# A change to a kernel

A Trainium2 kernel in raw Bass. Each change is traced through the code before it is run; then its result is given, and at the end why.

## The inputs

The reference program's inputs, by name, type and shape:

~~~text
x: float32 [32, 64, 512]
ctx_4096: float32 [32, 64, 512]
g_xattn: float32 [1]
g_ffn: float32 [1]
L0_xattn_Wq: float32 [4096, 512]
L0_xattn_Wk: float32 [1024, 512]
L0_xattn_Wv: float32 [1024, 512]
L0_xattn_Wd: float32 [512, 4096]
L0_ffn_qweight: int32 [512, 384]
L0_ffn_weight_scale: float32 [512, 1]
L0_ffn_weight_zero_point: float32 [512, 1]
L0_ffn_bias: float32 [512]
~~~

## The kernel

This version passes the check below. Parts that the changes do not touch are left out, as marked.

~~~python
from contextlib import ExitStack
import concourse.bass as bass
from concourse import mybir
F32 = mybir.dt.float32
F16 = mybir.dt.float16
I32 = mybir.dt.int32
ALU = mybir.AluOpType
ACT = mybir.ActivationFunctionType
AX = mybir.AxisListType
P = 128
B, S, D = 32, 64, 512
HEADS, GROUPS, DK = 32, 8, 128
HPG = HEADS // GROUPS
KC = D // P
TOKENS = B * S
BT = 512
BLOCKS = TOKENS // BT
TILES = BT // P
BPB = BT // S
PAIRS = HPG // 2
HI, LO = 0, 1
# ... lines 22 to 27 stand in the diff
Q_SCALE = 2.0 ** -15
K_SCALE = 2.0 ** -20
P_SCALE = 2.0 ** 10
AV_SCALE = 2.0 ** -10
SCORE_UNSCALE = 1.0 / (XN_SCALE * W_SCALE * Q_SCALE * W_SCALE * W_SCALE * K_SCALE) * DK ** -0.5
Y_UNSCALE = 1.0 / (W_SCALE * W_SCALE * K_SCALE * W_SCALE)
MASKED = -3.0e38
EXPONENT = 0x7F800000
RSQRT_MAGIC = 0x5F3759DF
def build(nc, x, ctxT, wqT, wkT, wvT, wdT, g_x, g_f, qw, w_scale, w_zero, bias, out):
    with ExitStack() as stack:
        def sb(name, shape, dt=F32):
            return stack.enter_context(nc.sbuf_tensor(name, shape, dt))
        def bank(name):
            return stack.enter_context(nc.psum_tensor(name, [P, BT], F32))
# ... lines 43 to 45 left out
        xT = sb("xT", [P, 2, KC, TOKENS], F16)
        cT = sb("cT", [P, 2, KC, TOKENS], F16)
        raw_q = sb("raw_q", [P, HPG, KC, DK])
        raw_k = sb("raw_k", [P, KC, DK])
        raw_v = sb("raw_v", [P, KC, DK])
        raw_d = sb("raw_d", [P, HPG, D])
        wq = sb("wq", [P, 2, HPG, KC, DK], F16)
        wk = sb("wk", [P, 2, KC, DK], F16)
        wv = sb("wv", [P, 2, KC, DK], F16)
# ... lines 55 to 65 left out
        ff_raw = shared[:, 0:1536].bitcast(I32).rearrange("p (c n) -> p c n", c=3)
        ff_w = shared[:, 1536:2560].bitcast(F16).rearrange("p (j n) -> p j n", j=4)
        ff_rows = shared[:, 2560:4096].rearrange("p (r n) -> p r n", r=3)
        ZERO_ROW, SCALE_ROW, BIAS_ROW = range(3)
        xn = sb("xn", [P, SLOTS, D])
        xh = sb("xh", [P, SLOTS, 2, D], F16)
        xs = [raw_q[:, i, :, :].rearrange("p k n -> p (k n)") for i in range(HPG)]
        ident = sb("ident", [P, P], F16)
# ... lines 74 to 86 left out
        w_mul = sb("w_mul", [P, 4])
# ... lines 88 to 107 left out
        py = [bank("py0"), bank("py1")]
        av = [bank("av0"), bank("av1")]
        ps = bank("ps")
        pp = bank("pp")
# ... lines 112 to 118 left out
        wd_ld = sem("wd_ld")
        ff_ld = sem("ff_ld")
# ... lines 121 to 132 left out
        w_inv_ok = sem("w_inv_ok")
        w_mul_ok = sem("w_mul_ok")
# ... lines 135 to 137 left out
        wq_hi, wq_lo = sem("wq_hi"), sem("wq_lo")
# ... lines 139 to 141 left out
        c_max_ok, c_red_ok, c_grd_ok, c_pow_ok, c_inv_ok, c_mul_ok = [
            sem(s) for s in ("c_max_ok", "c_red_ok", "c_grd_ok", "c_pow_ok", "c_inv_ok", "c_mul_ok")]
        c_hi, c_scaled, c_lo = sem("c_hi"), sem("c_scaled"), sem("c_lo")
        bn_ok = sem("bn_ok")
        mv_ok = sem("mv_ok")
        seed_ok = sem("seed_ok")
        rs_ok = sem("rs_ok")
        xn_ok = sem("xn_ok")
        x_hi, x_lo = sem("x_hi"), sem("x_lo")
        xT_mm = sem("xT_mm")
        xT_ok = sem("xT_ok")
# ... lines 153 to 167 left out
        ffw_int, ffw_ok = sem("ffw_int"), sem("ffw_ok")
# ... lines 169 to 185 left out
        def scales(g):
            return g + 3
# ... lines 188 to 197 left out
        def _(sp):
# ... lines 199 to 201 left out
            def load_ctx(tb):
                wait(sp, c_scaled, KC * (tb - 1))
                wait(sp, c_lo, KC * (tb - 1))
                sp.dma_start(c_raw[:, tb % 2, :], ctxT[tb]).then_inc(c_ld[tb], 16)
            def load_q(g):
                sp.dma_start(raw_q[:, :, :, :], wqT[g].rearrange("p (h k n) -> p h k n", h=HPG, k=KC)).then_inc(wq_ld, 16)
            def load_kv(g):
                sp.dma_start(raw_k[:, :, :], wkT[g].rearrange("p (k n) -> p k n", k=KC)).then_inc(wkv_ld, 16)
                sp.dma_start(raw_v[:, :, :], wvT[g].rearrange("p (k n) -> p k n", k=KC)).then_inc(wkv_ld, 16)
            def load_d(g):
                sp.dma_start(raw_d[:, :, :], wdT[g].rearrange("p (h n) -> p h n", h=HPG)).then_inc(wd_ld, 16)
# ... lines 213 to 221 left out
            for h in range(HPG):
                sp.dma_start(raw_q[:, h, :, :],
                             wqT[0][:, h * D:(h + 1) * D].rearrange("p (k n) -> p k n", k=KC)).then_inc(wq0_ld[h], 16)
# ... lines 225 to 236 left out
            def step(g, tb, first, last):
                _, tbm, m = following(g, tb)
                if not last and tb == 0:
                    sp.wait_ge(wq_hi, 4 * (g + 1))
# ... lines 241 to 250 left out
                if last and tb == 0:
                    sp.wait_ge(c_scaled, BLOCKS)
                    sp.wait_ge(c_lo, 4 * BLOCKS)
                    sp.dma_start(ff_raw, qw.rearrange("c p n -> p c n")).then_inc(ff_ld, 16)
                    sp.dma_start(ff_rows[:, ZERO_ROW, :], w_zero.partition_broadcast(P)).then_inc(ff_ld, 16)
                    sp.dma_start(ff_rows[:, SCALE_ROW, :], w_scale.partition_broadcast(P)).then_inc(ff_ld, 16)
                    sp.dma_start(ff_rows[:, BIAS_ROW, :], bias.partition_broadcast(P)).then_inc(ff_ld, 16)
# ... lines 258 to 273 left out
        def _(pool):
            pool.memset(ident[:, :], 0.0).then_inc(const_0, 1)
# ... lines 276 to 284 left out
            def reduce_ctx(tb):
                pool.wait_ge(c_max_ok, tb + 1)
                pool.partition_all_reduce(c_all[:, tb:tb + 1], c_max[:, tb:tb + 1], P,
                                          bass.bass_isa.ReduceOp.max).then_inc(c_red_ok, 1)
# ... lines 289 to 293 left out
            def ctx_lo(tb, chunks=range(KC)):
                for kc in chunks:
                    pool.wait_ge(c_scaled, KC * tb + kc + 1)
                    pool.tensor_tensor(cT[:, LO, kc, toks(tb)], c_raw[:, tb % 2, kc * BT:(kc + 1) * BT],
                                       cT[:, HI, kc, toks(tb)], ALU.subtract).then_inc(c_lo, 1)
            def ln_lo(t):
                pool.wait_ge(x_hi, t + 1)
                pool.tensor_tensor(xh[:, t % SLOTS, LO, :], xn[:, t % SLOTS, :], xh[:, t % SLOTS, HI, :],
                                   ALU.subtract).then_inc(x_lo, 1)
            def ln_rstd(call):
                pool.wait_ge(seed_ok, 4 * (call + 1))
                count = 12 * call
                def chained(ins):
                    nonlocal count
                    count += 1
                    ins.then_inc(rs_ok, 1)
                    pool.wait_ge(rs_ok, count)
                for i in range(3):
                    y = rs[:, i, :]
                    chained(pool.tensor_tensor(rs_t[:, :], y, y, ALU.mult))
                    chained(pool.tensor_tensor(rs_t[:, :], rs_t[:, :], half_var[:, :], ALU.mult))
                    chained(pool.tensor_scalar(rs_t[:, :], rs_t[:, :], 1.5, 1.0 if i < 2 else XN_SCALE,
                                               ALU.add, ALU.mult))
                    chained(pool.tensor_tensor(rs[:, i + 1, :] if i < 2 else rstd[:, :], rs_t[:, :], y, ALU.mult))
# ... lines 318 to 327 left out
            ln_rstd(0)
            reduce_w(1, slice(0, 1))
            pool.wait_ge(w_red_ok, 1)
            for t in range(2):
                ln_lo(t)
            ln_rstd(1)
            reduce_ctx(0)
            pool.wait_ge(c_red_ok, 1)
            reduce_w(3, slice(1, 3))
            pool.wait_ge(w_red_ok, 2)
            ctx_lo(0, (0, 1))
            ln_lo(TILES)
            ln_lo(TILES + 1)
            ctx_lo(0, (2, 3))
            ln_lo(TILES + 2)
# ... lines 343 to 374 stand in the diff
                        residual(t)
                        if tb > 1:
                            ffn_add(t - TILES)
            groups(pool, step)
            ln_rstd(2 * BLOCKS - 1)
            for t in range((BLOCKS - 1) * TILES, BLOCKS * TILES):
# ... lines 381 to 385 left out
        def _(act):
            def split_ctx(tb, chunks=range(KC)):
                if 0 in chunks:
                    act.wait_ge(c_ld[tb], 16)
                    act.wait_ge(c_mul_ok, tb + 1)
                for kc in chunks:
                    part = c_raw[:, tb % 2, kc * BT:(kc + 1) * BT]
                    act.activation(cT[:, HI, kc, toks(tb)], part, ACT.Copy, scale=c_mul[:, tb:tb + 1]).then_inc(c_hi, 1)
                    act.activation(part, part, ACT.Copy, scale=c_mul[:, tb:tb + 1]).then_inc(c_scaled, 1)
            def split_wq(g, h):
                if h == 0:
                    act.wait_ge(w_mul_ok, scales(g) if not isinstance(g, int) or g > 0 else 1)
                act.activation(wq[:, HI, h, :, :], raw_q[:, h, :, :], ACT.Copy,
                               scale=w_mul[:, 0:1]).then_inc(wq_hi, 1)
            def split_wk(g, count):
                act.wait_ge(w_mul_ok, count)
                act.activation(wk[:, HI, :, :], raw_k[:, :, :], ACT.Copy, scale=w_mul[:, 1:2]).then_inc(wk_hi, 1)
            def split_wv(g):
                act.activation(wv[:, HI, :, :], raw_v[:, :, :], ACT.Copy, scale=w_mul[:, 2:3]).then_inc(wv_hi, 1)
            def split_wd(g):
                wait(act, y_mm, 16 * g)
                for h in range(HPG):
                    act.activation(wd[:, HI, h, :], raw_d[:, h, :], ACT.Copy, scale=w_mul[:, 3:4]).then_inc(wd_hi, 1)
            def q_part(m, h):
                act.wait_ge(q_mm, 4 * m + h + 1)
                act.activation(q[:, HI, :, h, :], pa[h % 2][:, :].rearrange("p (b s) -> p b s", b=BPB), ACT.Copy,
                               scale=Q_SCALE).then_inc(q_hi, 1)
            def k_part(m):
                act.wait_ge(k_mm, m + 1)
                act.activation(k[:, HI, :], pa[0][:, :], ACT.Copy, scale=K_SCALE).then_inc(k_hi, 1)
# ... lines 416 to 420 left out
            def ln_hi(t, summed):
                act.wait_ge(xn_ok, t + 1)
                wait(act, xT_mm, t - SLOTS + 1)
                act.activation(xh[:, t % SLOTS, HI, :], xn[:, t % SLOTS, :], ACT.Copy,
                               accum_out=x_sum[:, t - BLOCKS * TILES:t - BLOCKS * TILES + 1] if summed else None).then_inc(x_hi, 1)
            def ln_out(t):
                act.wait_ge(xT_mm, t + 1)
                at = t % (BLOCKS * TILES) * P
                act.copy(xT[:, :, :, at:at + P],
                         av[t % 2][:, :].bitcast(F16).rearrange("p (c k n) -> p c k n", c=2, k=KC)).then_inc(xT_ok, 1)
# ... lines 431 to 433 left out
            def p_part(n, p):
                act.wait_ge(norm_ok, 2 * n + p + 1)
                act.copy(pr[:, p, :, HI, :], sc[:, p, :, :]).then_inc(p_hi, 1)
            def p_transposed(n, p):
                act.wait_ge(pT_mm, 2 * n + p + 1)
                act.copy(pT[:, :, 2 * p:2 * p + 2, :],
                         pp[:, :].bitcast(F16).rearrange("p (b e s) -> p b e s", b=BPB, e=2)).then_inc(pT_ok, 1)
            def av_part(n, j):
                act.wait_ge(av_mm, 4 * n + j + 1)
                for bb in range(2):
                    at = (2 * j + bb) * S
                    last = act.activation(att[:, HI, :, at:at + S],
                                          av[j % 2][:, bb * 256:(bb + 1) * 256].rearrange("p (h s) -> p h s", h=HPG),
                                          ACT.Copy, scale=AV_SCALE)
                last.then_inc(av_hi, 1)
            for t in range(SLOTS):
# ... lines 450 to 458 stand in the diff
            split_ctx(0, (0, 1))
            q_part(0, 1)
            split_wk(0, 2)
            split_wv(0)
            ln_hi(TILES, False)
            ln_hi(TILES + 1, False)
            q_part(0, 2)
            split_ctx(0, (2, 3))
            ln_hi(TILES + 2, False)
            q_part(0, 3)
            ln_out(TILES)
            ln_out(TILES + 1)
# ... lines 471 to 483 stand in the diff
                ahead = not (last and tb == BLOCKS - 1)
                reweigh = tb == 2 and not last
                ln = ln_tiles(tb, first, last)
# ... lines 487 to 523 stand in the diff
                    v_part(m, tbm % 2)
                av_part(n, 2)
                if reweigh:
                    for h in range(HPG):
# ... lines 528 to 534 stand in the diff
            groups(act, step)
            t0 = (2 * BLOCKS - 1) * TILES
            for t in range(SLOTS):
                ln_hi(t0 + t, True)
            ln_out(t0)
            ln_hi(t0 + SLOTS, True)
            for t in range(1, TILES):
                ln_out(t0 + t)
        @block.vector
        def _(dve):
            def power_of_two(raw, guarded, pow2, inverse, factor, cols, red_ok, grd_ok, pow_ok, inv_ok_, mul_ok, count):
# ... lines 546 to 548 left out
                dve.tensor_scalar(pow2[:, cols].bitcast(I32), guarded[:, cols].bitcast(I32), EXPONENT, None,
                                  ALU.bitwise_and).then_inc(pow_ok, 1)
# ... lines 551 to 553 left out
                dve.tensor_scalar(factor[:, cols], inverse[:, cols], W_SCALE, None, ALU.mult).then_inc(mul_ok, 1)
            def ctx_max(tb):
                dve.wait_ge(c_ld[tb], 16)
                dve.tensor_reduce(c_max[:, tb:tb + 1], c_raw[:, tb % 2, :], AX.X, ALU.max,
                                  apply_absolute_value=True).then_inc(c_max_ok, 1)
            def ctx_scale(tb):
                power_of_two(c_all, c_grd, c_pow, c_inv, c_mul, slice(tb, tb + 1),
                             c_red_ok, c_grd_ok, c_pow_ok, c_inv_ok, c_mul_ok, tb + 1)
            def weight_max(g, which):
# ... lines 563 to 566 left out
                for i, raw in enumerate((raw_q[:, :, :, :].rearrange("p h k n -> p (h k n)"),
# ... lines 568 to 572 left out
                    if i == 3:
                        dve.wait_ge(wd_ld, 16 * (g + 1))
# ... lines 575 to 586 left out
            def weight_products(g, count):
                for i in range(2):
                    dve.tensor_tensor(w_prod[:, i:i + 1], w_pow[:, 2 * i:2 * i + 1], w_pow[:, 2 * i + 1:2 * i + 2],
                                      ALU.mult).then_inc(w_prod_ok, 1)
                dve.wait_ge(w_mul_ok, count)
            def unscale(g, cols, count):
# ... lines 593 to 596 left out
                dve.tensor_scalar(f_score[:, cols], c_pow[:, cols], w_now[:, 0:1], SCORE_UNSCALE,
                                  ALU.mult, ALU.mult).then_inc(f_ok, 1)
                wait(dve, y_ok, 16 * g)
                dve.tensor_scalar(f_y[:, cols], c_pow[:, cols], w_now[:, 1:2], tgy[:, 0:1],
                                  ALU.mult, ALU.mult).then_inc(f_ok, 1)
                dve.wait_ge(f_ok, count)
            def lo_part(out, in0, scale, hi, done):
                dve.scalar_tensor_tensor(out=out, in0=in0, scalar=scale, in1=hi,
                                         op0=ALU.mult, op1=ALU.subtract).then_inc(done, 1)
            def split_wq(g, h):
                dve.wait_ge(wq_hi, 4 * g + h + 1)
                lo_part(wq[:, LO, h, :, :], raw_q[:, h, :, :], w_mul[:, 0:1], wq[:, HI, h, :, :], wq_lo)
# ... lines 609 to 614 left out
            def split_wd(g):
                for h in range(HPG):
                    dve.wait_ge(wd_hi, 4 * g + h + 1)
                    lo_part(wd[:, LO, h, :], raw_d[:, h, :], w_mul[:, 3:4], wd[:, HI, h, :], wd_lo)
            def q_part(m, h):
                dve.wait_ge(q_hi, 4 * m + h + 1)
                lo_part(q[:, LO, :, h, :], pa[h % 2][:, :].rearrange("p (b s) -> p b s", b=BPB), Q_SCALE,
                        q[:, HI, :, h, :], q_lo)
            def k_part(m):
                dve.wait_ge(k_hi, m + 1)
                lo_part(k[:, LO, :], pa[0][:, :], K_SCALE, k[:, HI, :], k_lo)
# ... lines 626 to 629 left out
            def scores(n, tb, p):
                dve.wait_ge(s_mm, 2 * n + p + 1)
                dve.scalar_tensor_tensor(out=sc[:, p, :, :], in0=ps[:, :].rearrange("p (b s) -> p b s", b=BPB),
                                         scalar=f_score[:, tb:tb + 1], in1=mask[:, :, :].to_broadcast([P, BPB, S]),
                                         op0=ALU.mult, op1=ALU.add).then_inc(s_masked, 1)
# ... lines 635 to 640 left out
            def normalise(n, p):
                dve.wait_ge(exp_ok, 2 * n + p + 1)
                dve.tensor_reduce(row_sum[:, p, :], sc[:, p, :, :], AX.X, ALU.add).then_inc(sum_ok, 1)
                dve.wait_ge(sum_ok, 2 * n + p + 1)
                dve.reciprocal(row_inv[:, p, :], row_sum[:, p, :]).then_inc(inv_ok, 1)
                dve.wait_ge(inv_ok, 2 * n + p + 1)
                dve.scalar_tensor_tensor(out=sc[:, p, :, :], in0=sc[:, p, :, :], scalar=P_SCALE,
                                         in1=row_inv[:, p, :].unsqueeze(2).to_broadcast([P, BPB, S]),
                                         op0=ALU.mult, op1=ALU.mult).then_inc(norm_ok, 1)
# ... lines 650 to 653 left out
            def av_part(n, j):
                dve.wait_ge(av_hi, 4 * n + j + 1)
                for bb in range(2):
                    at = (2 * j + bb) * S
                    last = dve.scalar_tensor_tensor(
# ... lines 659 to 662 left out
            def y_part(n, tb, j):
                dve.wait_ge(y_mm, 4 * n + j + 1)
                t = tb * TILES + j
                dve.scalar_tensor_tensor(out=xacc[:, t, :], in0=py[j % 2][:, :], scalar=f_y[:, tb:tb + 1],
                                         in1=xacc[:, t, :], op0=ALU.mult, op1=ALU.add).then_inc(y_ok, 1)
            def ln_bn(tb, t, second):
                if second:
                    dve.wait_ge(y_ok, 4 * (BLOCKS * (GROUPS - 1) + tb) + t + 1)
                elif tb == 0:
                    dve.wait_ge(x0_ld[t], 16)
                else:
                    dve.wait_ge(x_ld[tb], 16)
                dve.bn_stats(bn[:, t, :], xacc[:, tb * TILES + t, :]).then_inc(bn_ok, 1)
            def ln_stats(tb, second):
                call = tb + (BLOCKS if second else 0)
                for t in range(TILES):
                    dve.wait_ge(bn_ok, TILES * call + t + 1)
                    dve.bn_aggr(mv[:, t, :], bn[:, t, :]).then_inc(mv_ok, 1)
                dve.wait_ge(mv_ok, TILES * (call + 1))
                dve.tensor_scalar(var_e[:, :], mv[:, :, 1], LN_EPS, None, ALU.add).then_inc(seed_ok, 1)
                dve.tensor_scalar(half_var[:, :], mv[:, :, 1], LN_EPS, -0.5, ALU.add, ALU.mult).then_inc(seed_ok, 1)
                dve.wait_ge(seed_ok, 4 * call + 2)
                dve.tensor_scalar(rs_bits[:, :], var_e[:, :].bitcast(I32), 1, None,
                                  ALU.logical_shift_right).then_inc(seed_ok, 1)
                dve.wait_ge(seed_ok, 4 * call + 3)
                dve.tensor_scalar(rs[:, 0, :].bitcast(I32), rs_bits[:, :], -1.0, float(RSQRT_MAGIC),
                                  ALU.mult, ALU.add).then_inc(seed_ok, 1)
            def ln_norm(t):
                dve.wait_ge(rs_ok, 12 * (t // TILES + 1))
                wait(dve, x_lo, t - SLOTS + 1)
                at = t % TILES
                dve.tensor_scalar(xn[:, t % SLOTS, :], xacc[:, t % (BLOCKS * TILES), :], mv[:, at, 0:1],
                                  rstd[:, at:at + 1], ALU.subtract, ALU.mult).then_inc(xn_ok, 1)
            def ln_lo(t):
                dve.wait_ge(x_hi, t + 1)
                dve.wait_ge(x_lo, t)
# ... lines 699 to 711 stand in the diff
                                  ALU.mult).then_inc(row_ok, 1)
                dve.wait_ge(row_ok, 1)
                dve.scalar_tensor_tensor(out=ff_rows[:, ZERO_ROW, :], in0=ff_rows[:, ZERO_ROW, :], scalar=-1.0,
                                         in1=ff_rows[:, SCALE_ROW, :], op0=ALU.mult, op1=ALU.mult).then_inc(row_ok, 1)
                dve.wait_ge(row_ok, 3)
            def ffn_zero(t):
                dve.wait_ge(xb_ok, t + 1)
                dve.wait_ge(x_hi, BLOCKS * TILES + t + 1)
                dve.scalar_tensor_tensor(out=xacc[:, t, :], in0=ff_rows[:, ZERO_ROW, :], scalar=x_sum[:, t:t + 1],
                                         in1=xacc[:, t, :], op0=ALU.mult, op1=ALU.add).then_inc(xr_ok, 1)
            def ffn_scaled(t):
                wait(dve, out_pool, t - HPG + 1)
                dve.wait_ge(f_mm, t + 1)
                dve.tensor_tensor(xs[t % HPG], ffn_bank(t)[:, :], ff_rows[:, SCALE_ROW, :], ALU.mult).then_inc(f_scaled, 1)
            for t in range(TILES):
                ln_bn(0, t, False)
            ln_stats(0, False)
            first_wq_max()
# ... lines 730 to 735 stand in the diff
            split_wq(0, 0)
            for t in range(TILES):
                ln_bn(1, t, False)
            ln_stats(1, False)
            ctx_max(0)
            split_wq(0, 1)
            split_wq(0, 2)
            ctx_scale(0)
            weight_max(0, (1, 2))
            q_part(0, 0)
            split_wq(0, 3)
            weight_scale(0, slice(1, 3), 2)
            q_part(0, 1)
            ln_norm(TILES)
            ln_norm(TILES + 1)
            split_wk(0)
            ln_norm(TILES + 2)
            q_part(0, 2)
# ... lines 754 to 770 stand in the diff
            def step(g, tb, first, last):
                n = 4 * g + tb
                gm, tbm, m = following(g, tb)
                ahead = not (last and tb == BLOCKS - 1)
                reweigh = tb == 2 and not last
                ln = ln_tiles(tb, first, last)
                final = last and tb == BLOCKS - 1
                if first:
                    if tb == 0:
                        dve.wait_ge(const_ok, 3)
                    unscale(g, slice(tb, tb + 1), 2 * (tb + 1))
# ... lines 782 to 806 stand in the diff
                p_part(n, 1)
                if reweigh:
                    weight_scale(g + 1, slice(0, 4), scales(g + 1))
                    weight_products(g + 1, scales(g + 1))
                if last and tb == 2:
                    for t in range(TILES):
# ... lines 813 to 838 stand in the diff
                        weight_max(g + 1, ((0,), (1, 2), (3,), ())[j])
                    if reweigh:
                        if j < 2:
                            split_wq(g + 1, 2 * j)
                            split_wq(g + 1, 2 * j + 1)
# ... lines 844 to 857 stand in the diff
            ffn_scaled(t0 - TILES + 1)
            for t in range(SLOTS):
                ln_norm(BLOCKS * TILES + t0 + t)
            ln_lo(BLOCKS * TILES + t0)
            ln_norm(BLOCKS * TILES + t0 + SLOTS)
            ffn_scaled(t0 - TILES + 2)
            ln_lo(BLOCKS * TILES + t0 + 1)
            ffn_scaled(t0 - TILES + 3)
            ln_lo(BLOCKS * TILES + t0 + 2)
            ffn_zero(t0)
            ln_lo(BLOCKS * TILES + t0 + 3)
            for t in range(t0, t0 + TILES):
                if t > t0:
                    ffn_zero(t)
                ffn_scaled(t)
# ... lines 873 to 877 left out
        def _(pe):
# ... lines 879 to 887 left out
            def q_unit(gm, tbm, m, h, in_first):
                pe.wait_ge(wq_hi, 4 * gm + h + 1)
                pe.wait_ge(wq_lo, 4 * gm + h + 1)
                if h == 0:
                    if in_first:
                        pe.wait_ge(xT_ok, TILES * (tbm + 1))
                    wait(pe, k_hi, m)
                    wait(pe, k_lo, m)
                elif h == 1:
                    wait(pe, v_hi, m)
                    wait(pe, v_lo, m)
                else:
                    pe.wait_ge(q_hi, 4 * m + h - 1)
                    pe.wait_ge(q_lo, 4 * m + h - 1)
                product(pa[h % 2][:, :], lambda a, i: wq[:, a, h, i, :], lambda b, i: xT[:, b, i, toks(tbm)],
                        KC).then_inc(q_mm, 1)
            def k_unit(gm, tbm, m, in_first):
                pe.wait_ge(wk_hi, gm + 1)
                pe.wait_ge(wk_lo, gm + 1)
                pe.wait_ge(q_hi, 4 * m + 3)
                pe.wait_ge(q_lo, 4 * m + 3)
                def chunk(i):
                    if in_first:
                        pe.wait_ge(c_hi, KC * tbm + i + 1)
                        pe.wait_ge(c_lo, KC * tbm + i + 1)
                product(pa[0][:, :], lambda a, i: wk[:, a, i, :], lambda b, i: cT[:, b, i, toks(tbm)],
                        KC, chunk).then_inc(k_mm, 1)
            def v_unit(gm, tbm, m, tiles):
                if 0 in tiles:
                    pe.wait_ge(wv_hi, gm + 1)
                    pe.wait_ge(wv_lo, gm + 1)
# ... lines 919 to 971 left out
            def ln_transpose(t, av_before):
                pe.wait_ge(x_hi, t + 1)
                pe.wait_ge(x_lo, t + 1)
                wait(pe, xT_ok, t - 1)
                wait(pe, av_hi, av_before)
                wait(pe, av_lo, av_before)
                bank16 = av[t % 2][:, :].bitcast(F16)
                for c in (HI, LO):
                    for i in range(KC):
                        if t < BLOCKS * TILES:
                            part = xh[:, t % SLOTS, c, i * P:(i + 1) * P]
                        else:
                            part = xh[:, t % SLOTS, c, :].rearrange("p (i j) -> p j i", j=KC)[:, i, :]
                        at = (c * KC + i) * P
                        last = pe.transpose(bank16[:, at:at + P], part, ident[:, :])
                last.then_inc(xT_mm, 1)
            def ffn_unit(t, n):
                if t == 0:
                    pe.wait_ge(ffw_ok, 4)
                pe.wait_ge(xT_ok, BLOCKS * TILES + t + 1)
                if t == 0:
                    pe.wait_ge(y_ok, 4 * n)
                if t == TILES:
                    pe.wait_ge(k_hi, n + 1)
                    pe.wait_ge(k_lo, n + 1)
                    pe.wait_ge(v_hi, n + 1)
                    pe.wait_ge(v_lo, n + 1)
                wait(pe, f_scaled, t - 1)
                for i in range(KC):
                    for a in (HI, LO):
                        last = pe.matmul(ffn_bank(t)[:, :], xT[:, a, i, t * P:(t + 1) * P], ff_w[:, i, :],
# ... lines 1003 to 1008 stand in the diff
                q_unit(0, 0, 0, h, True)
            k_unit(0, 0, 0, True)
            ln_transpose(TILES, 0)
            ln_transpose(TILES + 1, 0)
            v_unit(0, 0, 0, range(TILES))
            ln_transpose(TILES + 2, 0)
            ln_transpose(TILES + 3, 0)
            def step(g, tb, first, last):
                n = 4 * g + tb
                gm, tbm, m = following(g, tb)
                ahead = not (last and tb == BLOCKS - 1)
                in_first = first and tbm > 0
                ln = ln_tiles(tb, first, last)
                final = last and tb == BLOCKS - 1
# ... lines 1023 to 1061 stand in the diff
                if ahead:
                    v_unit(gm, tbm, m, range(TILES // 2, TILES))
                if last and tb == 2:
                    pe.wait_ge(f_scaled, TILES)
                y_unit(g, n, 0)
                av_unit(n, tb % 2, 2)
                y_unit(g, n, 1)
# ... lines 1069 to 1080 stand in the diff
    import concourse.bacc as bacc
    from concourse.bass_utils import run_bass_kernel_spmd
    a = {name: np.asarray(v) for name, v in inputs.items()}
    laid = {
        "x": a["x"].reshape(BLOCKS * TILES, P, D),
        "ctxT": a["ctx_4096"].reshape(BLOCKS, BT, KC, P).transpose(0, 3, 2, 1).reshape(BLOCKS, P, KC * BT),
        "wqT": a["L0_xattn_Wq"].reshape(GROUPS, HPG, DK, KC, P).transpose(0, 4, 1, 3, 2).reshape(GROUPS, P, HPG * KC * DK),
        "wkT": a["L0_xattn_Wk"].reshape(GROUPS, DK, KC, P).transpose(0, 3, 2, 1).reshape(GROUPS, P, KC * DK),
        "wvT": a["L0_xattn_Wv"].reshape(GROUPS, DK, KC, P).transpose(0, 3, 2, 1).reshape(GROUPS, P, KC * DK),
# ... lines 1090 to 1105 left out
~~~

## The check

Each version is built for the chip and then run in the instruction-level simulator with its race detector on. The run must end, and the outputs must be finite and agree with the reference within bounds. A version can fail by a data race, a semaphore race, a deadlock, NaN or inf, wrong values, a read of memory that it has not written, or a refusal by the build. The simulator fills memory that was never written with NaN and refuses most reads of bytes that still belong to an earlier tile. The race detector takes semaphore waits and drains, with what follows from them, as order. Queue order serves between TensorE's matmuls and transposes, except in the row-tile case below; on another engine it does not order a compute instruction's write after an earlier compute instruction's read, whatever the distance. It also counts as data races, when nothing orders them, two engines on one PSUM bank and 32-partition quadrant, reads included; two matmuls from different row tiles of one tiling mode into one bank and quadrant; and two Pool instructions in which different Q7 cores both read or both write the same 16 partitions, the cores being counted from each operand's start partition. A wait on an engine's compute instruction covers its earlier compute instructions. Most reads of SBUF or PSUM bytes last written under another tensor's name are refused, padding included.

## Change 1, to the kernel above

~~~diff
--- before.py
+++ after.py
@@ -22,6 +22,7 @@
 PASSES = ((HI, HI), (HI, LO), (LO, HI))
 SLOTS = 3
 FFN_POOL_TILES = BLOCKS * TILES - 1
+WARM_UP = 16
 LN_EPS = 1e-5
 XN_SCALE = 2.0 ** 8
 W_SCALE = 2.0 ** 12
@@ -343,32 +344,25 @@
             ln_lo(TILES + 3)
             pool.wait_ge(c_lo, KC)
             pool.wait_ge(x_lo, 2 * TILES)
+            reduce_ctx(1)
+            pool.wait_ge(c_red_ok, 2)
             reduce_w(4, slice(3, 4))
             pool.wait_ge(w_red_ok, 3)
-            reduce_ctx(1)
-            pool.wait_ge(c_red_ok, 2)
             ctx_lo(1)
-            ln_rstd(2)
             def step(g, tb, first, last):
                 ln = ln_tiles(tb, first, last)
-                if last and ln is not None:
+                if first and tb in (1, 2):
+                    pool.wait_ge(x_lo, (tb + 2) * TILES if tb == 1 else BLOCKS * TILES)
+                    reduce_ctx(tb + 1)
+                    pool.wait_ge(c_red_ok, tb + 2)
+                    ctx_lo(tb + 1)
+                if ln is not None:
                     ln_rstd(ln // TILES)
-                if ln is not None:
-                    ln_lo(ln)
-                    ln_lo(ln + 1)
-                    ln_lo(ln + 2)
-                    ln_lo(ln + 3)
-                if first and tb < 2:
-                    pool.wait_ge(c_lo, KC * (tb + 2))
-                    pool.wait_ge(x_lo, ln + TILES)
-                    reduce_ctx(tb + 2)
-                    pool.wait_ge(c_red_ok, tb + 3)
-                    ctx_lo(tb + 2)
-                if first and tb == 0:
-                    ln_rstd(3)
+                    for t in range(TILES):
+                        ln_lo(ln + t)
                 if not last and tb == 1:
                     if first:
-                        pool.wait_ge(c_lo, KC * BLOCKS)
+                        pool.wait_ge(x_lo, BLOCKS * TILES)
                     reduce_w(4 * (g + 2), slice(0, 4))
                 if last and tb > 0:
                     for t in range((tb - 1) * TILES, tb * TILES):
@@ -450,9 +444,9 @@
                 ln_hi(t, False)
             ln_out(0)
             ln_hi(SLOTS, False)
-            split_wq(0, 0)
             for t in range(1, TILES):
                 ln_out(t)
+            act.wait_ge(wq_hi, 1)
             for h in range(1, HPG):
                 split_wq(0, h)
             q_part(0, 0)
@@ -471,13 +465,12 @@
             ln_hi(TILES + 3, False)
             k_part(0)
             ln_out(TILES + 2)
+            split_ctx(1, (0,))
             v_part(0, 0)
             ln_out(TILES + 3)
             act.wait_ge(g_ld, 32)
             act.activation(tg[:, :], gates[:, :], ACT.Tanh).then_inc(tanh_ok, 1)
-            act.wait_ge(w_mul_ok, scales(0))
-            split_wd(0)
-            split_ctx(1)
+            split_ctx(1, (1, 2, 3))
             def step(g, tb, first, last):
                 n = 4 * g + tb
                 gm, tbm, m = following(g, tb)
@@ -487,37 +480,43 @@
                 if ahead:
                     q_part(m, 0)
                 exp(n, 0)
-                if tb == 0 and not first:
-                    act.wait_ge(wd_ld, 16 * (g + 1))
+                if tb == 0:
+                    if first:
+                        act.wait_ge(w_mul_ok, scales(0))
+                    else:
+                        act.wait_ge(wd_ld, 16 * (g + 1))
                     split_wd(g)
-                if ln is not None:
-                    ln_hi(ln, last)
-                    ln_hi(ln + 1, last)
+                if last and tb > 0:
+                    ln_hi(ln, True)
+                    ln_hi(ln + 1, True)
                 if ahead:
                     q_part(m, 1)
-                if ln is not None:
-                    ln_out(ln)
+                if first and tb in (1, 2):
+                    split_ctx(tb + 1, (0, 1))
                 p_part(n, 0)
                 exp(n, 1)
-                if ln is not None:
+                if last and tb > 0:
+                    ln_hi(ln + 2, True)
+                if ahead:
+                    q_part(m, 2)
+                if first and tb in (1, 2):
+                    split_ctx(tb + 1, (2, 3))
+                if last and tb > 0:
+                    ln_out(ln)
                     ln_out(ln + 1)
-                if ahead:
-                    q_part(m, 2)
-                if ln is not None:
-                    ln_hi(ln + 2, last)
                 p_part(n, 1)
-                if ln is not None:
-                    ln_hi(ln + 3, last)
+                if last and tb > 0:
+                    ln_hi(ln + 3, True)
                 if ahead:
                     q_part(m, 3)
                 p_transposed(n, 0)
-                if ln is not None:
+                if last and tb > 0:
                     ln_out(ln + 2)
                 if ahead:
                     k_part(m)
+                if last and tb > 0:
+                    ln_out(ln + 3)
                 p_transposed(n, 1)
-                if ln is not None:
-                    ln_out(ln + 3)
                 av_part(n, 0)
                 av_part(n, 1)
                 if ahead:
@@ -528,7 +527,12 @@
                         split_wq(g + 1, h)
                 av_part(n, 3)
                 if first and tb < 2:
-                    split_ctx(tb + 2)
+                    for t in range(SLOTS):
+                        ln_hi(ln + t, False)
+                    ln_out(ln)
+                    ln_hi(ln + SLOTS, False)
+                    for t in range(1, TILES):
+                        ln_out(ln + t)
                 if reweigh:
                     split_wk(g + 1, scales(g + 1))
                     split_wv(g + 1)
@@ -699,13 +703,15 @@
                 dve.wait_ge(xn_ok, t + 1)
                 dve.tensor_tensor(xh[:, t % SLOTS, LO, :], xn[:, t % SLOTS, :], xh[:, t % SLOTS, HI, :],
                                   ALU.subtract).then_inc(x_lo, 1)
-            def ffn_weights():
-                dve.wait_ge(ff_ld, 64)
-                for j, (word, shift) in enumerate(((0, 0), (0, 6), (1, 0), (2, 0))):
-                    dve.tensor_scalar(xn[:, j % 2, :].bitcast(I32), ff_raw[:, word, :], shift, 63,
-                                      ALU.logical_shift_right, ALU.bitwise_and).then_inc(ffw_int, 1)
-                    dve.wait_ge(ffw_int, j + 1)
-                    dve.tensor_copy(ff_w[:, j, :], xn[:, j % 2, :].bitcast(I32)).then_inc(ffw_ok, 1)
+            def ffn_weight(j):
+                if j == 0:
+                    dve.wait_ge(ff_ld, 64)
+                word, shift = ((0, 0), (0, 6), (1, 0), (2, 0))[j]
+                dve.tensor_scalar(xn[:, j % 2, :].bitcast(I32), ff_raw[:, word, :], shift, 63,
+                                  ALU.logical_shift_right, ALU.bitwise_and).then_inc(ffw_int, 1)
+                dve.wait_ge(ffw_int, j + 1)
+                dve.tensor_copy(ff_w[:, j, :], xn[:, j % 2, :].bitcast(I32)).then_inc(ffw_ok, 1)
+            def ffn_rows():
                 dve.tensor_scalar(ff_rows[:, SCALE_ROW, :], ff_rows[:, SCALE_ROW, :], tg[:, 1:2], 1.0 / XN_SCALE,
                                   ALU.mult, ALU.mult).then_inc(row_ok, 1)
                 dve.tensor_scalar(ff_rows[:, BIAS_ROW, :], ff_rows[:, BIAS_ROW, :], tg[:, 1:2], None,
@@ -730,6 +736,8 @@
             for t in range(SLOTS):
                 ln_norm(t)
             weight_scale(0, slice(0, 1), 1)
+            dve.wait_ge(w_mul_ok, 1)
+            dve.tensor_scalar(wq[:, HI, 0, :, :], raw_q[:, 0, :, :], w_mul[:, 0:1], None, ALU.mult).then_inc(wq_hi, 1)
             ln_norm(SLOTS)
             ln_lo(2)
             ln_lo(3)
@@ -754,17 +762,13 @@
             split_wv(0)
             q_part(0, 3)
             ln_norm(TILES + 3)
+            ctx_max(1)
+            k_part(0)
+            ctx_scale(1)
             weight_max(0, (3,))
-            k_part(0)
-            ctx_max(1)
             v_part(0)
             weight_scale(0, slice(3, 4), 3)
             weight_products(0, 3)
-            ctx_scale(1)
-            split_wd(0)
-            for t in range(TILES):
-                ln_bn(2, t, False)
-            ln_stats(2, False)
             dve.wait_ge(tanh_ok, 1)
             dve.tensor_scalar(tgy[:, :], tg[:, 0:1], Y_UNSCALE, None, ALU.mult).then_inc(tgy_ok, 1)
             dve.wait_ge(tgy_ok, 1)
@@ -782,25 +786,30 @@
                 elif tb == 0:
                     unscale(g, slice(0, BLOCKS), 2 * BLOCKS + 2 * g)
                 scores(n, tb, 0)
-                if ln is not None:
+                if first and tb in (1, 2):
+                    ctx_max(tb + 1)
+                if final:
+                    ffn_scaled(TILES)
+                if last and tb > 0:
                     ln_norm(ln)
                     ln_norm(ln + 1)
                 if ahead:
                     q_part(m, 0)
                 scores(n, tb, 1)
-                if final:
-                    ffn_scaled(TILES)
-                normalise(n, 0)
+                if first and tb in (1, 2):
+                    ctx_scale(tb + 1)
                 if final:
                     ffn_scaled(TILES + 1)
+                normalise(n, 0)
+                if last and tb > 0:
+                    ln_norm(ln + 2)
                 if ahead:
                     q_part(m, 1)
                 p_part(n, 0)
-                normalise(n, 1)
                 if final:
                     ffn_scaled(TILES + 2)
-                if ln is not None:
-                    ln_norm(ln + 2)
+                normalise(n, 1)
+                if last and tb > 0:
                     ln_norm(ln + 3)
                 if ahead:
                     q_part(m, 2)
@@ -813,26 +822,39 @@
                         ffn_scaled(t)
                 if ahead:
                     q_part(m, 3)
-                if tb == 0 and not first:
+                if tb == 0:
                     split_wd(g)
+                if first and tb == 1:
+                    for t in range(TILES):
+                        ln_bn(3, t, False)
                 if ahead:
                     k_part(m)
+                if first and tb == 1:
+                    ln_stats(3, False)
                 if final:
                     ffn_scaled(TILES + 3)
                 av_part(n, 0)
                 av_part(n, 1)
                 if ahead:
                     v_part(m)
-                if first and tb < 2:
-                    ctx_max(tb + 2)
+                if first and tb == 0:
+                    for t in range(TILES):
+                        ln_bn(2, t, False)
                 for j in range(TILES):
                     y_part(n, tb, j)
                     if last:
                         ln_bn(tb, j, True)
                     if j < 2:
                         av_part(n, j + 2)
-                    if first and tb == 0:
-                        ln_bn(3, j, False)
+                    if first and tb == 0 and j == 0:
+                        ln_stats(2, False)
+                    if first and tb < 2 and j == 1:
+                        for t in range(SLOTS):
+                            ln_norm(ln + t)
+                    if first and tb < 2 and j == 2:
+                        ln_norm(ln + SLOTS)
+                    if last and tb == 0:
+                        ffn_weight(j)
                     if last and tb > 0:
                         ffn_zero((tb - 1) * TILES + j)
                     if tb == 1 and not last:
@@ -844,14 +866,10 @@
                         elif j == 2:
                             split_wk(g + 1)
                             split_wv(g + 1)
-                    if first and tb < 2 and j == 1:
-                        ctx_scale(tb + 2)
-                if first and tb == 0:
-                    ln_stats(3, False)
                 if last:
                     ln_stats(tb, True)
                 if last and tb == 0:
-                    ffn_weights()
+                    ffn_rows()
             groups(dve, step)
             t0 = (BLOCKS - 1) * TILES
             ffn_scaled(t0 - TILES)
@@ -1003,6 +1021,10 @@
                                          start=(i == 0 and a == HI), stop=(i == KC - 1 and a == LO))
                 last.then_inc(f_mm, 1)
             pe.wait_ge(const_ok, 1)
+            pe.wait_ge(seed_ok, 4)
+            for _ in range(WARM_UP):
+                pe.matmul(pp[:, :], ident[:, :], ident[:, :].unsqueeze(1).to_broadcast([P, BT // P, P]),
+                          start=True, stop=True)
             for t in range(TILES):
                 ln_transpose(t, 0)
             for h in range(HPG):
@@ -1023,39 +1045,38 @@
                 score_unit(n, 0)
                 if final:
                     ffn_unit(TILES, n)
+                    ffn_unit(TILES + 1, n)
                 if ahead:
                     q_unit(gm, tbm, m, 0, in_first)
                 score_unit(n, 1)
                 if final:
-                    ffn_unit(TILES + 1, n)
                     ffn_unit(TILES + 2, n)
                 if ahead:
                     q_unit(gm, tbm, m, 1, in_first)
-                if ln is not None:
+                    q_unit(gm, tbm, m, 2, in_first)
+                if last and tb > 0:
                     ln_transpose(ln, 4 * n)
                     ln_transpose(ln + 1, 4 * n)
-                if ahead:
-                    q_unit(gm, tbm, m, 2, in_first)
                 if last and tb == 2:
                     for t in range(TILES):
                         ffn_unit(t, n)
                 if ahead:
                     q_unit(gm, tbm, m, 3, in_first)
                 p_transpose(n, 0)
+                if last and tb > 0:
+                    ln_transpose(ln + 2, 4 * n)
                 if final:
                     ffn_unit(TILES + 3, n)
                 if ahead:
                     k_unit(gm, tbm, m, in_first)
-                if ln is not None:
-                    ln_transpose(ln + 2, 4 * n)
+                if last and tb > 0:
+                    ln_transpose(ln + 3, 4 * n)
                 p_transpose(n, 1)
-                if ln is not None:
-                    ln_transpose(ln + 3, 4 * n)
                 if ahead:
                     v_unit(gm, tbm, m, range(TILES // 2))
-                if first and n == 0:
-                    pe.wait_ge(xT_ok, 3 * TILES)
-                elif ln is not None:
+                if first and tb < 3:
+                    pe.wait_ge(xT_ok, (tb + 2) * TILES if tb < 2 else BLOCKS * TILES)
+                elif last and tb > 0:
                     pe.wait_ge(xT_ok, ln + TILES)
                 av_unit(n, tb % 2, 0)
                 av_unit(n, tb % 2, 1)
@@ -1069,12 +1090,18 @@
                 av_unit(n, tb % 2, 3)
                 y_unit(g, n, 2)
                 y_unit(g, n, 3)
+                if first and tb < 2:
+                    for t in range(TILES):
+                        ln_transpose(ln + t, 4 * n + 4)
             groups(pe, step)
             n = BLOCKS * GROUPS
             for t in range((BLOCKS - 2) * TILES, (BLOCKS - 1) * TILES):
                 ffn_unit(t, n)
-            for t in range((BLOCKS - 1) * TILES, BLOCKS * TILES):
-                ln_transpose(BLOCKS * TILES + t, 4 * n)
+            t0 = (BLOCKS - 1) * TILES
+            ln_transpose(BLOCKS * TILES + t0, 4 * n)
+            for t in range(t0, t0 + TILES):
+                if t + 1 < t0 + TILES:
+                    ln_transpose(BLOCKS * TILES + t + 1, 4 * n)
                 ffn_unit(t, n)
 def kernel(**inputs):
     import numpy as np
~~~

### Trace

1. The hunks, in order.
- Constants: `WARM_UP = 16`.
- Pool: `reduce_ctx(1)` moves before `reduce_w(4, ...)`. `ln_rstd(2)` moves into step 0, and `ln_rstd(3)` moves from step 0 to step 1. `reduce_ctx(2)` and `reduce_ctx(3)` move to the starts of first-group steps 1 and 2. The wait before the step's `reduce_w` becomes `x_lo`.
- ACT: `split_wq(0, 0)` leaves and `wait_ge(wq_hi, 1)` arrives. `split_ctx` is cut into parts, `split_wd(0)` enters step 0, and first-group LN moves to step ends.
- DVE: `ffn_weights` becomes `ffn_weight(j)` plus `ffn_rows`. DVE makes the HI part of `wq` head 0. LN calls 2 and 3, `ctx_max`, `ctx_scale`, `split_wd` and the `ffn_scaled` calls move.
- PE: 16 matmuls into `pp`, moved transposes and `ffn_unit` calls, new `xT_ok` thresholds, and an interleaved tail.

2. Does `wq_hi` keep its order with two writers? DVE waits `w_mul_ok >= 1`, writes `wq[:, HI, 0]` and makes count 1. ACT waits for 1 before its heads 1 to 3 make 2 to 4. DVE's `split_wq(0, 0)` waits `wq_hi >= 1` before reading HI. ACT's lost `w_mul_ok` wait follows from count 1. The operation is SBUF to SBUF with a [P,1] scalar, which is legal on VectorE. Closed.

3. Who writes what the warm-up reads? `pe.wait_ge(const_ok, 1)` precedes it, the same wait that guards `ident` for the transposes. `seed_ok >= 4` is met by `ln_stats(0)`, whose increments all come from DVE. The output is 512 fp32 columns, one bank. The moving operand has 4 x 128 = 512 elements. The Trainium skill states that matmuls complete in program order, so later `pp` transposes come after it. Each warm-up matmul has `start=True`, so old bits do not matter.

4. Do the LN calls keep their buffers? The DVE order is stats 0, norms 0-3, stats 1, norms 4-7. Step 0 then has bn and stats 2 (`seed_ok` 12), and norms 8-10 at j=1 after `rs_ok >= 36`. Norm 11 follows at j=2 after `x_lo >= 9`. Step 1 has stats 3 (`seed_ok` 16) and norms 12-15. `bn` is rewritten only after `mv_ok` covered its reads, and `mv` after `bn_ok` covered the norms. Pool rewrites `rstd` after `seed_ok`, which covers earlier norms. Closed.

5. Can the end of step 0 deadlock? ACT `ln_hi(8)` needs `xn_ok` 9, from DVE j=1. PE reaches `ln_transpose(8)` after `y_unit(3)`, which needs no more than earlier `y_part`s and `av_part`s. Pool gives `x_lo` 9 after `x_hi` 9. DVE's norm 11 then proceeds, and `ln_hi(11)` needs `xT_mm` 9. The next use of the `av` banks waits `xT_ok` 12 in step 1 and 16 in step 2, matching transposes 8-11 and 12-15. There is no cycle.

6. Can the context split starve? `split_ctx(1, (0,))` needs `c_mul_ok` 2. DVE reaches `ctx_scale(1)` after `k_part(0)`, whose ACT half is already issued. Pool needs `c_lo` 4 and `x_lo` 8, both earlier. In step 1, DVE `ctx_max(2)` precedes Pool's reduction, then `ctx_scale(2)` frees ACT before `k_unit` needs `c_lo` 12. Step 2 has the same shape, after `reduce_w(8)` is fed by DVE in step 1. No deadlock here.

7. Is Pool ordered around its cross-partition reductions? At start-up every reduction is fenced: `reduce_ctx(1)`, wait `c_red_ok` 2, `reduce_w(4)`, wait `w_red_ok` 3, then `ctx_lo(1)`. In step 1, `x_lo >= 12` covers `ln_lo(11)`, then `reduce_ctx(2)` and `c_red_ok` 3. After `ln_lo(15)`, `x_lo >= 16` precedes `reduce_w(8, ...)`. No wait on `w_red_ok` is printed after that call.

8. What does Pool issue next? At g=0, tb=2 it issues `pool.wait_ge(x_lo, BLOCKS * TILES)`, value 16, already reached before `reduce_w(8)`. `reduce_ctx(3)` follows. Does its own `c_max_ok >= 4` order it? That count comes from `ctx_max(3)`, which DVE issues right after `scores(n, 2, 0)`. DVE consumes the group-1 weight reduction only in `weight_scale(g + 1, ...)`, after `p_part(n, 1)` of that step, so later than `ctx_max(3)`. The load of block 3 depends on `c_scaled` and `c_lo` 8. PE's score work for tb=2 uses group-0 weights. None of these follows from the fourth `w_red_ok`.

9. Does that lack of order count? The two reductions use different bytes (`c_max` and the weight maxima). The Trainium skill's GPSIMD page says consecutive Pool instructions are not a barrier between Q7 cores. An all-reduce over 128 partitions carries data across core shares, so the pair `reduce_w(8)` and `reduce_ctx(3)` is exposed. Before the change, nothing but ordered work followed `reduce_w(8)`: the next reduction, at g=1, waited for maxima that DVE made after consuming `w_red_ok`. The body of `reduce_w` is left out, and how cores are counted in a reduction is not printed.

10. Is the FFN weight scratch safe? `ffn_weight(2)` rewrites `xn[:, 0]`. The wait `ffw_int >= 2` in j=1 covers the j=0 copy. j=3 is covered by `ffw_int >= 3`. `ff_ld >= 64` precedes the first read, and `ffw_ok` reaches 4 before `ffn_unit(0)`. `ffn_rows` follows before any `ffn_zero`.

11. Does the last group hold? `ln_hi(ln + 2)` needs `xT_mm` of earlier tiles only, and `ln_hi(ln + 3)` needs the transpose of `ln`, issued before. In the final step `ffn_unit(5)` needs `f_scaled` 4 and `ffn_unit(6)` needs 5, given by `ffn_scaled(TILES)` before `scores(n, tb, 1)`. In the tail, `ln_transpose` runs one tile ahead, and `ffn_unit(12)` needs `f_scaled` 11, which DVE gives before `ffn_zero(12)`. It closes.

12. `split_wd(0)` in step 0: ACT waits `w_mul_ok` 3, DVE waits `wd_hi` per head, and both are issued before DVE's first `y_part`. Closed.

13. Weighing: data flow, counts and bank hand-overs close. The one place left open is the unfenced pair on Pool at g=0 between tb=1 and tb=2. It is met on every schedule if the detector spreads a reduction over the cores. The forecast is a data race there, with real doubt because the core assignment of the reduction is not shown.

Verdict before the run: it fails with a data race (chance of passing: 46 in 100).

### Result

The version passed the check.

## Why change 1 passed

A near version failed with a data race:

~~~text
RaceCondition: Single-core race (core 0)
READ(w_mul) without proper synchronization with prior op WRITE(w_mul) which is DVE instruction #24, but this READ is only synchronized with DVE instructions through #23.
Prior Instruction I-1502 : DVE TensorScalarPtr wait:S[w_inv_ok]>=1 out=[dt.float32@w_mul_set:[[4, 128], [1, 1]]] in=[dt.float32@w_inv_set:[[4, 128], [1, 1]], 4096] op0=AluOpType.mult reverse0=False op1=AluOpType.bypass reverse1=False apply_transpose=False is_tensor_scalar_addr=False is_scalar_tensor_tensor=False is_tensor_tensor_scan=False negate_second_output=False  update:S[w_mul_ok]++1
[cut]
~~~

From that version to this one:

~~~diff
--- before.py
+++ after.py
@@ -737,4 +737,5 @@
                 ln_norm(t)
             weight_scale(0, slice(0, 1), 1)
+            dve.wait_ge(w_mul_ok, 1)
             dve.tensor_scalar(wq[:, HI, 0, :, :], raw_q[:, 0, :, :], w_mul[:, 0:1], None, ALU.mult).then_inc(wq_hi, 1)
             ln_norm(SLOTS)
~~~

The riskiest new access is DVE's own read of `w_mul[:, 0:1]` as the scalar operand that makes the HI half of `wq` head 0. The same engine writes that column just before, as the last instruction of `weight_scale(0, slice(0, 1), 1)`. `dve.wait_ge(w_mul_ok, 1)` stands between the two.

The near version differs only in lacking that line. Its message names the writer, DVE #24, which updates `w_mul_ok`, and says the read is synchronized only through #23. The writer's own wait on `w_inv_ok` orders what came before it, not its result.

The rule is in the message, and the Trainium skill's VectorE page agrees: the DRAIN does not make a same-engine read-after-write safe, and a [P,1] statistic used as the next op's scalar was read stale on trn2.

Before the change the first read was on ACT, behind `act.wait_ge(w_mul_ok, ...)` in `split_wq(0, 0)`. That wait left with the call. `act.wait_ge(wq_hi, 1)` replaces it, since DVE's increment comes after its own wait on `w_mul_ok`. ACT's heads 1 to 3, which test nothing themselves, are therefore ordered too, and `wq_hi` counts 1, then 2 to 4.

The trace in hindsight. Step 9 went wrong. It says "the pair `reduce_w(8)` and `reduce_ctx(3)` is exposed" because an all-reduce "carries data across core shares". The check counts Q7 cores from each operand's start partition. The printed `reduce_ctx` passes `c_all[:, tb:tb + 1]` and `c_max[:, tb:tb + 1]` over all 128 partitions from 0, so core k has partitions 16k to 16k+15. Two such instructions on different bytes give no pair of different cores on the same 16 partitions. Nothing printed gives the weight reduction another start partition, so steps 7 and 8 found a missing wait that no rule required. The passing run reported no race there.

Step 13 then ranked this guess above the accesses with a definite rule. Step 2 quoted the deciding wait, `w_mul_ok >= 1`, but closed on the `wq_hi` count and operand legality. It never named the adjacent same-engine write and read of `w_mul` as the hazard. The counts in the other steps hold on recount.

To carry over. When work moves onto the engine that produced its [P,1] scalar just before, check for a wait on the producer's semaphore between them, and check what replaces the wait that left with the old call. Before calling two Pool instructions a core race, compare the start partitions of their operands.
